# A change to a kernel

A Trainium2 kernel in raw Bass. Each change is traced through the code before it is run; then its result is given, and at the end why.

## The inputs

From the reference program:

~~~python
kernel_name = 'mk_gps_d1_gnn_r8_819f4f'
~~~

The reference program's inputs, by name, type and shape:

~~~text
x: float32 [6250, 256]
src: int32 [100000]
dst: int32 [100000]
L0_gnn_Wq: float32 [256, 256]
L0_gnn_Wk: float32 [256, 256]
L0_gnn_Wv: float32 [256, 256]
L0_gnn_Wo: float32 [256, 256]
L0_gnn_gamma: float32 [256]
L0_gnn_beta: float32 [256]
L0_mix_Wqkv: float32 [256, 768]
L0_mix_Wout: float32 [256, 256]
L0_mix_gamma: float32 [256]
L0_ffn_attention_mask: float32 [8, 1, 1, 512]
L0_ffn_wr: float32 [256, 1]
L0_ffn_br: float32 [1]
L0_ffn_w1: float32 [256, 1024]
L0_ffn_b1: float32 [1024]
L0_ffn_w2: float32 [1024, 256]
L0_ffn_b2: float32 [256]
~~~

## The kernel

This version passes the check below. Parts that the changes do not touch are left out, as marked.

~~~python
from contextlib import ExitStack
import numpy as np
import concourse.bass as bass
from concourse import mybir
F32 = mybir.dt.float32
BF16 = mybir.dt.bfloat16
I32 = mybir.dt.int32
ALU = mybir.AluOpType
ACT = mybir.ActivationFunctionType
AX = mybir.AxisListType.X
P = 128
N, D = 6250, 256
E = 100000
HEADS, DH = 8, 32
FF = 4 * D
NB = -(-N // P)
NLAST = N - (NB - 1) * P
TILES = -(-E // P)
ELAST = E - (TILES - 1) * P
GROUP = 16
QUADS = GROUP // 4
STEPS = -(-(TILES + NB - 1) // GROUP) * GROUP
TURNS = STEPS // GROUP
SROWS = -(-STEPS // P)
# ... lines 25 to 29 left out
HW = DH + 1
AW = HEADS * HW
# ... lines 32 to 36 left out
TAB_Q, TAB_OPEN, TAB_SHUT = range(3)
TABS = 3
class Tally:
    def __init__(self, eng, sem):
        self.eng, self.sem, self.base, self.n, self.turn, self.per = eng, sem, 0, 0, None, 0
# ... lines 42 to 44 left out
    def inc(self, ins):
        ins.then_inc(self.sem, 1)
        self.n += 1
    def wait(self):
        self.eng.wait_ge(self.sem, self.now())
    def link(self, ins):
        self.inc(ins)
        self.wait()
    def enter(self, turn, per):
        self.base, self.n, self.turn, self.per = self.base + self.n, 0, turn, per
    def leave(self, turns):
        assert self.n == self.per, (self.n, self.per)
        self.base, self.n, self.turn = self.base + turns * self.per, 0, None
# ... lines 58 to 90 left out
def prepare_phase(nc, m, a):
    X = m.arena[:, 0:NB * D].rearrange("p (b c) -> p b c", b=NB)
    take = Carver(m.arena, NB * D)
    by_step = lambda v: v.rearrange("p (r e) -> p r e", r=SROWS)
    ENDI, ENDF = take(SROWS, I32), take(SROWS)
    BELOW = take(SROWS * NB).rearrange("p (r b) -> p r b", r=SROWS)
    CUT, BLK, START = take(NB), take(NB), take(NB)
    SID, BF, TF, OFF = (take(SROWS) for _ in range(4))
    THIRD = [take(SROWS) for _ in range(3)]
    TI = take(SROWS, I32)
    TABF = take(TABS * SROWS).rearrange("p (k r) -> p k r", k=TABS)
    TABI = take(P, I32)
    PADI = take(P, I32)
    PASSED = take(SROWS * NB).rearrange("p (r b) -> p r b", r=SROWS)
    DROW, SROW, KEY, MASK, MASK2 = (by_step(take(SROWS * P)) for _ in range(5))
    DINT, SINT = (by_step(take(SROWS * P, I32)) for _ in range(2))
    RELB = by_step(take(SROWS * P // 2, BF16))
    EN = by_step(take(SROWS * 3))
    G = by_step(take(SROWS * 3 * GROUP))
    REF = by_step(take(SROWS * 4))
    BEFORE = by_step(take(SROWS * 3))
    CARRY, RELC = BEFORE[:, :, 1], take(SROWS)
    PI, LOWI, HIGHI = take(1, I32), take(1, I32), take(1, I32)
    LOW, HIGH, IS0, IS1, SIGN, EDGE = (take(1) for _ in range(6))
    ROWH = take(P)
    CT = by_step(take(SROWS * CW))
# ... lines 117 to 120 left out
    MK, MV, KV = (pair(n) for n in (D, D, KVW))
    QM, XB = three(D), three(D)
    XT = pair(D).rearrange("p u (k t) -> p u k t", k=2)
    QR = take(2 * HEADS).rearrange("p (s h) -> p s h", s=2)
    TOP, TOPT = take(D), take(2)
    DIAG = take(D).rearrange("p (k c) -> p k c", k=2)
# ... lines 127 to 140 stand in the diff
        tiles_known, rel_known, rel_out = (sem(n) for n in ("tiles_known", "rel_known", "rel_out"))
        tab_known, tab_turned, tab_made, tab_out = (sem(n) for n in ("tab_known", "tab_turned", "tab_made", "tab_out"))
        ends_known, ends_out, ends_back, chunk_known, chunk_out = (sem(n) for n in (
            "ends_known", "ends_out", "ends_back", "chunk_known", "chunk_out"))
        pad_made, x_zeroed, rows_placed = sem("pad_made"), sem("x_zeroed"), sem("rows_placed")
        xn_made, turned, xt_made, done = (sem(n) for n in ("p_xn", "p_turned", "p_xt", "p_done"))
# ... lines 147 to 149 left out
        kv_out, mix_out = ([m.sem(f"{n}{u}") for u in range(2)] for n in ("p_kvo", "p_mixo"))
        xb_out, qs_out = (three_sems(n) for n in ("p_xbo", "p_qso"))
        xb_made, ones_set = sem("p_xb"), sem("p_ones")
        top_turned, diag_made, spread = (sem(n) for n in ("p_topt", "p_diag", "p_spread"))
        block = ctx.enter_context(nc.Block())
        real = lambda b: 0 <= b < NB
# ... lines 156 to 161 stand in the diff
            for r in range(whole + 1):
# ... lines 163 to 180 stand in the diff
                    sp.dma_start(m.tab_d[:, :], TABI[0:TABS * SROWS, :]).then_inc(tab_out, 16)
                if s == 11:
                    sp.wait_ge(ends_known, 1)
                    sp.dma_start(m.ends_d[1:1 + SALL, :].rearrange("(r p) k -> p r k", p=P), EN,
                                 allow_slow_non_contiguous=True).then_inc(ends_out, 16)
                    sp.dma_start(m.ends_d[0:1, :], REF[0:1, 0, 0:3]).then_inc(ends_out, 16)
                if 0 <= s - 12 < SROWS:
# ... lines 188 to 191 left out
                if 0 <= s - 14 < SROWS:
                    r = s - 14
                    sp.wait_ge(ends_out, 32)
                    sp.dma_start(G[:, r, :], m.ends_d[1 + r * P:1 + (r + 1) * P, :]
                                 .rearrange("(o g x) k -> g o (x k)", o=1, x=GROUP)
                                 .broadcast_to([P // GROUP, GROUP, 3 * GROUP])).then_inc(ends_back, 16)
                    sp.dma_start(BEFORE[:, r, :], m.ends_d[r * P:(r + 1) * P, :]
                                 .rearrange("(o g x) k -> g o (x k)", o=1, x=GROUP)[:, :, 0:3]
                                 .broadcast_to([P // GROUP, GROUP, 3])).then_inc(ends_back, 16)
                if s == 22:
                    sp.wait_ge(tab_out, 16)
                    sp.dma_start(m.TAB[:, :], m.tab_d[:, :].rearrange("(k r) p -> k (r p)", k=TABS)).then_inc(tab_out, 16)
                if s == 28:
# ... lines 205 to 212 stand in the diff
                b = s - 1
                if real(b):
                    u = b % 2
                    sp.wait_ge(kv_copied, b + 1)
                    if b == 0:
# ... lines 218 to 223 left out
                if real(b):
                    u = b % 3
                    sp.wait_ge(xb_made, b + 1)
                    sp.dma_start(m.xb_d[b * P:(b + 1) * P, :], XB[:, u, :]).then_inc(xb_out[u], 16)
# ... lines 228 to 231 left out
            sp.wait_ge(rel_out, 16 * SROWS)
            sp.wait_ge(chunk_out, 16)
            for u in range(3):
                last = 16 * len(range(u, NB, 3))
                sp.wait_ge(xn_out[u], last)
                sp.wait_ge(xb_out[u], last)
# ... lines 238 to 243 left out
        def _(pool):
            nc.gpsimd.memset(PADI[0:2, :], 0).then_inc(pad_made, 1)
            pool.wait_ge(pad_made, 1)
            nc.gpsimd.memset(PADI[0:1, :], NB * P).then_inc(pad_made, 1)
            nc.gpsimd.iota(SID, pattern=[[P, SROWS]], base=0, channel_multiplier=1,
                           allow_small_or_imprecise_dtypes=True).then_inc(made, 1)
            nc.gpsimd.iota(BLK, pattern=[[1, NB]], base=0, channel_multiplier=0,
                           allow_small_or_imprecise_dtypes=True).then_inc(made, 1)
            nc.gpsimd.iota(START, pattern=[[P, NB]], base=0, channel_multiplier=0,
                           allow_small_or_imprecise_dtypes=True).then_inc(made, 1)
            nc.gpsimd.memset(m.ident[:, :], 0.0).then_inc(made, 1)
            nc.gpsimd.memset(m.ones[:, :], 1.0).then_inc(made, 1)
            nc.gpsimd.memset(m.upper[:, :], 1.0).then_inc(made, 1)
            nc.gpsimd.iota(m.iota_row[:, :], pattern=[[1, P]], base=0, channel_multiplier=0,
                           allow_small_or_imprecise_dtypes=True).then_inc(made, 1)
            nc.gpsimd.iota(m.iota_col[:, :], pattern=[[0, 1]], base=0, channel_multiplier=1,
                           allow_small_or_imprecise_dtypes=True).then_inc(made, 1)
            nc.gpsimd.iota(PI, pattern=[[0, 1]], base=0, channel_multiplier=1).then_inc(made, 1)
            nc.gpsimd.iota(ROWH, pattern=[[1, HEADS], [0, GROUP]], base=0, channel_multiplier=0,
                           allow_small_or_imprecise_dtypes=True).then_inc(made, 1)
            pool.wait_ge(made, 10)
            nc.gpsimd.affine_select(out=m.ident[:, :], in_=m.ident[:, :], compare_op=ALU.not_equal, fill=1.0,
                                    base=0, pattern=[[-1, P]], channel_multiplier=1).then_inc(made, 1)
            nc.gpsimd.affine_select(out=m.upper[:, :], in_=m.upper[:, :], compare_op=ALU.is_ge, fill=0.0,
# ... lines 268 to 308 stand in the diff
                (m.rows[:, 2, :], full(a.L0_mix_gamma)), (m.rows[:, 3, :], full(a.L0_ffn_b2)),
# ... lines 310 to 321 stand in the diff
                b = s
                if real(b):
                    u = b % 2
                    act.wait_ge(turned, b + 1)
                    need(act, done, b - 1)
                    nc.scalar.activation(XT[:, u, :, :], PX[:, u, 0:D].rearrange("p (k t) -> p k t", k=2), ACT.Copy).then_inc(xt_made, 1)
                b = s - 1
                if real(b):
# ... lines 330 to 334 left out
                    nc.scalar.activation(m.QA[:, b * AW + AW:b * AW + AW + D], PP[:, u, 0:D], ACT.Copy)
                    if b >= 2:
                        act.wait_ge(kv_out[u], b // 2 * 16)
                    nc.scalar.activation(KV[:, u, 0:D], PP[:, u, D:2 * D], ACT.Copy)
                    nc.scalar.activation(KV[:, u, D:KVW].rearrange("p (h w) -> p h w", w=HW)[:, :, 0:DH],
# ... lines 340 to 347 stand in the diff
                    nc.scalar.activation(QM[:, b % 3, :], QM[:, b % 3, :], ACT.Exp).then_inc(q_exp, 1)
# ... lines 349 to 366 stand in the diff
                    if 2 <= b - first_row < SROWS + 2:
                        pe.wait_ge(rows_placed, b - first_row - 1)
                    for k in range(2):
                        ins = nc.tensor.transpose(PX[:, u, k * P:(k + 1) * P], XN[:, b % 3, k * P:(k + 1) * P], m.ident[:, :])
                    r = b - first_row
                    if 0 <= r < SROWS:
                        n = min(P, STEPS - r * P)
                        pe.wait_ge(rel_known, 1)
                        for k, rows in enumerate((DROW, SROW)):
                            ins = nc.tensor.transpose(PX[:, u, D + k * P:D + k * P + n], rows[0:n, r, :], m.ident[0:n, 0:n])
                    ins.then_inc(turned, 1)
# ... lines 378 to 393 stand in the diff
            ins.then_inc(top_turned, 1)
            pe.wait_ge(diag_made, 2)
            for k in range(2):
                ins = nc.tensor.matmul(PX[:, 1, k * P:(k + 1) * P], m.ones[:, :], DIAG[:, k, :], start=True, stop=True)
            ins.then_inc(spread, 1)
        @block.vector
# ... lines 400 to 466 stand in the diff
                nc.vector.tensor_scalar(XN[:, u, :], X[:, b, :], m.stat[:, b, 0:1], m.rstd[:, b:b + 1],
                                        ALU.subtract, ALU.mult).then_inc(xn_made, 1)
            def query(b):
                u = b % 3
                dve.wait_ge(q_exp, b + 1)
                t.link(nc.vector.tensor_reduce(QR[:, 1, :], head(QM[:, u, :]), AX, ALU.add))
                t.link(nc.vector.reciprocal(QR[:, 1, :], QR[:, 1, :]))
                nc.vector.scalar_tensor_tensor(out=head(QM[:, u, :]), in0=head(QM[:, u, :]), scalar=SCALE,
                                               in1=over(QR[:, 1, :]), op0=ALU.mult, op1=ALU.mult).then_inc(q_made, 1)
            def tops(b):
# ... lines 477 to 480 left out
                t.link(nc.vector.tensor_reduce(QR[:, 0, :], q, AX, ALU.max))
                if b >= 3:
                    dve.wait_ge(qs_out[b % 3], b // 3 * 16)
                nc.vector.tensor_tensor(head(QM[:, b % 3, :]), q, over(QR[:, 0, :]), ALU.subtract).then_inc(q_sub, 1)
                dve.wait_ge(mk_copied, b + 1)
                need(dve, maxed, b)
                n = NLAST if b == NB - 1 else P
                nc.vector.tensor_tensor(TOP[0:n, :], TOP[0:n, :], MK[0:n, u, :], ALU.max).then_inc(maxed, 1)
            def place(r):
# ... lines 490 to 492 left out
                t.inc(nc.vector.tensor_copy(m.REL[:, r * P:r * P + n], PX[:, u, D:D + n]))
                nc.vector.tensor_copy(m.SRC[:, r * P:r * P + n], PX[:, u, D + P:D + P + n]).then_inc(rows_placed, 1)
            def rows_known():
                dve.wait_ge(rows_in, 32 * SROWS)
                t.inc(nc.vector.tensor_copy(SROW, SINT))
                t.link(nc.vector.tensor_copy(KEY, DINT))
                t.link(nc.vector.tensor_tensor(DROW, KEY, last1(OFF).broadcast_to([P, SROWS, P]), ALU.add))
# ... lines 500 to 504 left out
            def ends_of_rows():
                t.link(nc.vector.scalar_tensor_tensor(out=KEY, in0=KEY, scalar=1.0, in1=MASK, op0=ALU.add, op1=ALU.mult))
                t.link(nc.vector.tensor_scalar(KEY, KEY, -1.0, None, ALU.add))
                t.inc(nc.vector.tensor_copy(EN[:, :, 2], BF))
                t.inc(nc.vector.memset(REF, -2.0))
                t.link(nc.vector.tensor_copy(EN[:, :, 0:2], KEY[:, :, 0:P:P - 1]))
                dve.sem_inc(ends_known, 1)
            def cuts():
                t.inc(nc.vector.tensor_tensor(CT[:, :, CUT0 + 1:CUT0 + P], KEY[:, :, 1:P], KEY[:, :, 0:P - 1], ALU.not_equal))
            def neighbours():
                dve.wait_ge(ends_back, 32 * SROWS)
# ... lines 516 to 520 left out
                for k in range(4):
                    t.inc(nc.vector.tensor_tensor(
                        CT[:, :, EQ0 + k * 2 * GROUP:EQ0 + (k + 1) * 2 * GROUP].rearrange("p r (e x) -> p r e x", e=2), keys,
                        REF[:, :, k:k + 1].rearrange("p r (o e) -> p r o e", o=1).broadcast_to([P, SROWS, 2, GROUP]),
                        ALU.not_equal))
                t.inc(nc.vector.tensor_tensor(CT[:, :, EQC0:EQC0 + 4], REF, BEFORE[:, :, 1:2].broadcast_to([P, SROWS, 4]),
                                              ALU.not_equal))
                t.link(nc.vector.scalar_tensor_tensor(out=RELC, in0=G[:, :, 2], scalar=float(-P), in1=CARRY,
# ... lines 529 to 531 left out
            def pairs():
                t.link(nc.vector.tensor_tensor(CT[:, :, XA0:XA0 + P], m.iota_row[:, :].rearrange("p (o n) -> p o n", o=1)
                                               .broadcast_to([P, SROWS, P]), last1(RELC).broadcast_to([P, SROWS, P]), ALU.is_equal))
                nc.vector.tensor_scalar(CT[:, :, XA0:XA0 + P], CT[:, :, XA0:XA0 + P], SIGN, IS1, ALU.mult,
                                        ALU.add).then_inc(chunk_known, 1)
            spreads(0)
            invert(0)
# ... lines 539 to 548 stand in the diff
                    rows_inside()
                if s == 9:
                    ends_of_rows()
                if s == 11:
                    t.link(nc.vector.memset(CT, 0.0))
                if s == 12:
                    cuts()
                if 0 <= s - first_row - 1 < SROWS:
# ... lines 557 to 568 left out
            t.link(nc.vector.tensor_reduce(TOPT, PX[:, 0, 0:D].rearrange("p (k t) -> p k t", k=2), AX, ALU.max))
            for k in range(2):
                nc.vector.tensor_scalar(DIAG[:, k, :], m.ident[:, :], TOPT[:, k:k + 1], None, ALU.mult).then_inc(diag_made, 1)
            dve.wait_ge(spread, 1)
            t.link(nc.vector.tensor_copy(m.TOPB[:, :], PX[:, 1, 0:D]))
def edge_phase(nc, m, a):
# ... lines 575 to 580 left out
    ZERO = take(AW // 2, BF16)
    RAW, YM, AWAY, AT = take(4), take(HEADS), take(1), take(8)
    assert take.at <= m.arena.shape[1]
    CT = spare(3 * XA0).rearrange("p (u w) -> p u w", u=3)
# ... lines 585 to 598 left out
    with ExitStack() as ctx:
        sem = lambda n: m.sem(n)
# ... lines 601 to 652 left out
        def _(sp):
            def load_rel(i, h):
                sp.dma_start(REL[:, h, :, :], m.rel_rows[ds(i * GROUP + 8 * h, 8), :].rearrange("(o s) e -> o s e", o=1)
                             .broadcast_to([P, 8, P])).then_inc(rel_in[h], 16)
            def load_chunk(i, u):
                sp.dma_start(CT[:, u, :], m.chunk_d[ds(i * GROUP, GROUP), 0:XA0].rearrange("(o j) w -> o j w", o=1)
                             .broadcast_to([HEADS, GROUP, XA0])).then_inc(chunk_in[u], 16)
            def load_pairs(i):
                sp.dma_start(XA, m.chunk_d[ds(i * GROUP, GROUP), XA0:XA0 + P].rearrange("(o j) w -> o j w", o=1)
                             .broadcast_to([HEADS, GROUP, P])).then_inc(pairs_in, 16)
# ... lines 663 to 695 left out
        def _(pool):
            def turn(i, k, u):
                for q in range(QUADS):
                    if i >= 3:
                        pool.wait_ge(stepped, (i - 3) * GROUP + 4 * q + 4)
                    pool.sem_inc(passed, 1)
# ... lines 702 to 714 left out
        def _(act):
            def hots_t(i, q):
# ... lines 717 to 722 left out
                nc.scalar.activation(OHT[:, h, a:a + 4, :], OHT[:, h, a:a + 4, :], ACT.Relu, scale=-1.0,
                                     bias=m.ones[:, 0:1]).then_inc(hot_t[h], 1)
# ... lines 725 to 733 left out
            def hots(c, q):
                act.wait_ge(spaced, c * 8 + (4 * q - 4))
                a = 4 * (q - 2)
                nc.scalar.activation(OH[:, 1, a:a + 4, :], OH[:, 1, a:a + 4, :], ACT.Relu, scale=-1.0,
                                     bias=m.ones[:, 0:1]).then_inc(hot_b, 1)
            def ends_of(c, q):
                return step_values(nc, m, mybir.EngineType.Activation, TAB_SHUT, c * GROUP + 4 * q, 4, NB * AW * 4)
            def close(c, s, w):
                need(act, stepped, c * GROUP + s)
                need(act, shut, c * GROUP + s)
                nc.scalar.activation(m.QA[:, ds(w // 4, AW)], PA[:, ds(bank(w % 4), AW)], ACT.Copy).then_inc(shut, 1)
# ... lines 745 to 813 left out
        def _(pe):
# ... lines 815 to 841 left out
            def slot(grow, sums, at, to, extra, then_grow=None, then_sums=None):
                following = [None, None]
                ahead = 2 if grow and sums and sums[2] == 0 else 1
# ... lines 845 to 861 left out
            def turn_scores(c):
# ... lines 863 to 866 left out
                nc.tensor.transpose(PS_SC, SC, m.ident[:, :]).then_inc(sc_turned, 1)
# ... lines 868 to 930 left out
        def _(dve):
            def hots(c):
                need(dve, stepped, c * GROUP - 8)
                nc.vector.tensor_tensor(OH[:, 0, :, :], m.iota_row[:, :].rearrange("p (o n) -> p o n", o=1).broadcast_to([P, 8, P]),
                                        m.REL[:, ds(c * GROUP, 8)].rearrange("p (j o) -> p j o", o=1).broadcast_to([P, 8, P]),
                                        ALU.is_equal).then_inc(hot, 1)
# ... lines 937 to 941 left out
            def add_up(i, u, q):
# ... lines 943 to 945 left out
                nc.vector.tensor_reduce(SC.rearrange("p (h j) -> p j h", h=HEADS)[:, 4 * q:4 * q + 4, :],
                                        quad(u, q)[:, :, 0:D].rearrange("p j (h d) -> p j h d", d=DH), AX, ALU.add).then_inc(scored, 1)
            def weigh(c, u, q):
# ... lines 949 to 952 left out
                nc.vector.tensor_tensor(values, values, PS_EX.rearrange("p (h j o) -> p j h o", h=HEADS, o=1)[:, 4 * q:4 * q + 4, :, :]
                                        .broadcast_to([P, 4, HEADS, HW]), ALU.mult).then_inc(v_mulled, 1)
            def context_key(i):
                dve.wait_ge(mk_in, i * 16 + 16)
                need(dve, ctx_out, i)
                nc.vector.tensor_tensor(KX, MK, m.TOPB[:, :], ALU.subtract).then_inc(k_sub, 1)
# ... lines 959 to 962 left out
            def local_top(t, c, k, u):
                dve.wait_ge(sc_turned, c + 1)
                dve.wait_ge(chunk_in[u], k * 16 + 16)
                cut = CT[:, u, CUT0:CUT0 + P + 1]
# ... lines 967 to 971 left out
            def whole_top(t, c, u):
                dve.wait_ge(ends_spread, c + 1)
                cut = CT[:, u, CUT0:CUT0 + P + 1]
# ... lines 975 to 987 left out
                t.wait()
                dve.sem_inc(subbed, 1)
# ... lines 990 to 1061 left out
            t.wait()
# ... lines 1063 to 1070 left out
def output_phase(nc, m, a):
# ... lines 1072 to 1074 left out
    QI, NI, XB, BASE = (ring(4, D) for _ in range(4))
# ... lines 1076 to 1083 left out
    with ExitStack() as ctx:
        sem = lambda n: m.sem(n)
# ... lines 1086 to 1099 left out
        def _(sp):
# ... lines 1101 to 1105 left out
            def load_x(b):
                need(sp, summed, b - 3)
                sp.dma_start(XB[:, b % 4, :], m.xb_d[b * P:(b + 1) * P, :]).then_inc(xb_in[b % 4], 16)
# ... lines 1109 to 1125 left out
        def _(pool):
# ... lines 1127 to 1133 left out
            def add_x(b):
# ... lines 1135 to 1137 left out
                nc.gpsimd.tensor_tensor(YX[:, b % 3, :], YG[:, b % 3, :], XB[:, b % 4, :], ALU.add).then_inc(summed, 1)
# ... lines 1139 to 1145 left out
        def _(act):
# ... lines 1147 to 1157 left out
            def roots(t):
# ... lines 1159 to 1163 left out
                nc.scalar.activation(SD[:, t % 6, lo:hi], VAR[:, t % 6, lo:hi], ACT.Sqrt, bias=m.eps[:, :]).then_inc(rooted, 1)
# ... lines 1165 to 1168 left out
            def base(b):
                act.wait_ge(lined, 2 * b + 2)
                if b >= 4:
                    act.wait_ge(base_out[b % 4], b // 4 * 16)
                nc.scalar.activation(BASE[:, b % 4, :], X1(b), ACT.Identity, scale=LINE[:, b % 4, 1:2],
                                     bias=LINE[:, b % 4, 0:1]).then_inc(base_made, 1)
# ... lines 1175 to 1185 left out
        def _(pe):
# ... lines 1187 to 1215 left out
        def _(dve):
            t = Tally(dve, chain)
            def invert(c):
                lo, hi = (1 if c >= AHEAD else 2), (4 if c < NB else 2)
                dve.wait_ge(rooted, c + 1)
                nc.vector.reciprocal(SD[:, c % 6, lo:hi], SD[:, c % 6, lo:hi]).then_inc(inverted, 1)
                dve.wait_ge(inverted, c + 1)
            def scale(b):
                need(dve, summed, b - 2)
                nc.vector.scalar_tensor_tensor(out=YG[:, b % 3, :], in0=PO[:, b % 4, 0:D], scalar=SD[:, b % 6, 2:3],
                                               in1=m.rows[:, 0, :], op0=ALU.mult, op1=ALU.mult).then_inc(scaled, 1)
                nc.vector.scalar_tensor_tensor(out=PO[:, b % 4, D:2 * D], in0=PO[:, b % 4, D:2 * D], scalar=SD[:, b % 6, 3:4],
                                               in1=m.rows[:, 2, :], op0=ALU.mult, op1=ALU.mult).then_inc(scaled, 1)
# ... lines 1229 to 1251 left out
            nc.vector.reciprocal(RD, RD).then_inc(shares, 1)
# ... lines 1253 to 1257 left out
            dve.sem_inc(centred, 1)
# ... lines 1259 to 1272 left out
def feed_forward_phase(nc, m, a):
    KT = -(-KEEP // P)
# ... lines 1275 to 1296 left out
    with ExitStack() as ctx:
        sem = lambda n: m.sem(n)
        PH = ctx.enter_context(nc.psum_tensor("PFH", [P, 4, 512], F32))
        PY = ctx.enter_context(nc.psum_tensor("PFY", [P, 2, 512], F32))
        PX = ctx.enter_context(nc.psum_tensor("PFX", [P, 2, 512], F32))
        PS, PL = PX[:, 0, :], PX[:, 1, :]
        w_in, chain, counted, total, ties, tied, kept, ranked = (sem(n) for n in (
# ... lines 1304 to 1310 left out
        x_in, b_in, out_done = ([sem(f"{n}{b}") for b in range(4)] for n in ("f_x", "f_b", "f_out"))
        block = ctx.enter_context(nc.Block())
        @block.sync
        def _(sp):
            sp.dma_start(W1, a.L0_ffn_w1.rearrange("(k p) n -> p k n", p=P)).then_inc(w_in, 16)
            sp.dma_start(W2, a.L0_ffn_w2.rearrange("(c p) n -> p c n", p=P)).then_inc(w_in, 16)
        @block.gpsimd
        def _(pool):
# ... lines 1319 to 1321 left out
            def gather_x(i, n, first):
# ... lines 1323 to 1325 left out
                pool.sem_inc(passed, 1)
                for b in range(n):
                    gather(XG[:, b, :], m.xn2_d[:, :], IX[:, b:b + 1], x_in[b])
            def gather_base(i, b, first):
# ... lines 1330 to 1333 left out
                pool.sem_inc(passed, 1)
                gather(BG[:, b, :], a.out[:, :], IB[:, b:b + 1], b_in[b])
            def scatter(i, b, n):
# ... lines 1337 to 1339 left out
                pool.sem_inc(passed, 1)
# ... lines 1341 to 1360 left out
        def _(act):
            def copy_x(i, n):
                act.wait_ge(x_turned, i + 1)
                for k in range(2):
                    nc.scalar.activation(XT[:, k, 0:n], PX[:, k, 0:n], ACT.Copy).then_inc(x_copied, 1)
# ... lines 1366 to 1382 left out
        def _(pe):
            with pe.Fori(0, 8) as r:
                pe.wait_ge(counted, r + 1)
                nc.tensor.matmul(PS[:, 0:DIGIT - 1], m.ones[:, :], COUNT, start=True, stop=True).then_inc(total, 1)
# ... lines 1387 to 1389 left out
            nc.tensor.matmul(PS[:, 192:192 + NB], m.ones[:, :], TIE, start=True, stop=True).then_inc(tied, 1)
            pe.wait_ge(kept, 1)
            nc.tensor.matmul(PS[:, 256:256 + NB], m.upper[:, :], SEL, start=True, stop=True)
            nc.tensor.matmul(PS[:, 320:320 + NB], m.ones[:, :], SEL, start=True, stop=True).then_inc(ranked, 1)
# ... lines 1394 to 1439 left out
        def _(dve):
# ... lines 1441 to 1512 left out
            wide = lambda v: v.rearrange("p (b o) -> p b o", o=1).broadcast_to([P, NB, KT])
# ... lines 1514 to 1556 left out
def build_program(nc, a):
    m = Mem()
    with ExitStack() as ctx:
# ... lines 1560 to 1564 left out
        m.rows = sb("row_vectors", [P, 5, D])
        m.REL, m.SRC = sb("relative", [P, STEPS]), sb("source", [P, STEPS], I32)
        m.TAB = sb("step_tables", [TABS, SALL], I32)
        m.ident, m.ones, m.upper = sb("ident", [P, P]), sb("ones", [P, P]), sb("upper", [P, P])
        m.iota_row, m.iota_col = sb("iota_row", [P, P]), sb("iota_col", [P, 1])
        m.same_head, m.diag, m.pick = sb("same_head", [P, P]), sb("diag", [P, GROUP]), sb("pick", [P, 2, HEADS])
        m.stat, m.rstd = sb("stat", [P, NB, 2]), sb("rstd", [P, NB])
# ... lines 1572 to 1575 left out
        m.dst_rows, m.src_rows = dram("dst_rows", [TILES, P], I32), dram("src_rows", [TILES, P], I32)
# ... lines 1577 to 1582 left out
        for phase in (prepare_phase, edge_phase, output_phase, feed_forward_phase):
            used = []
            m.sem = lambda name: used.append(nc.alloc_semaphore(name)) or used[-1]
# ... lines 1586 to 1604 left out
~~~

## The check

Each version is built for the chip and then run in the instruction-level simulator with its race detector on. The run must end, and the outputs must be finite and agree with the reference within bounds. A version can fail by a data race, a semaphore race, a deadlock, NaN or inf, wrong values, a read of memory that it has not written, or a refusal by the build. The simulator fills memory that was never written with NaN and refuses most reads of bytes that still belong to an earlier tile.

## Change 1, to the kernel above

~~~diff
--- before.py
+++ after.py
@@ -127,14 +127,19 @@
     assert take.at <= m.arena.shape[1]
     last1 = lambda v: v.rearrange("p (r o) -> p r o", o=1)
     FULL = TILES - 1
-    PARTS = 7
-    each = NB // PARTS
+    sizes = [1, 2, 4] + [7] * (NB // 7 - 1)
+    PARTS = len(sizes)
+    begin = [sum(sizes[:g]) for g in range(PARTS + 1)]
+    assert begin[PARTS] == NB
+    part = [g for g in range(PARTS) for _ in range(sizes[g])]
+    ahead = [max(0, begin[g] - 5) if g > 2 else g - 1 for g in range(PARTS)]
     with ExitStack() as ctx:
         sem = lambda n: m.sem(n)
         three_sems = lambda n: [m.sem(f"{n}{u}") for u in range(3)]
         PX = ctx.enter_context(nc.psum_tensor("PX", [P, 2, 512], F32))
         PP = ctx.enter_context(nc.psum_tensor("PP", [P, 2, 6 * D], F32))
-        wp_in, w_in, e_in, rows_in, end_set, end_in = (sem(n) for n in ("wp_in", "w_in", "e_in", "rows_in", "end_set", "end_in"))
+        w_in, e_in, rows_in, end_set, end_in = (sem(n) for n in ("w_in", "e_in", "rows_in", "end_set", "end_in"))
+        wp_in = [sem(f"wp_in{g}") for g in range(3)]
         x_in = [sem(f"x_in{k}") for k in range(PARTS)]
         made, chain, counted, spread_set, stat_var, stat_std, stat_made = (sem(n) for n in (
             "const_made", "prep_chain", "counts_summed", "eps_set", "stat_var", "stat_std", "stat_made"))
@@ -156,6 +161,16 @@
         first_row = 9
         @block.sync
         def _(sp):
+            def rows(k):
+                if k < PARTS - 1:
+                    sp.dma_start(X[:, begin[k]:begin[k + 1], :],
+                                 a.x[begin[k] * P:begin[k + 1] * P, :].rearrange("(b p) c -> p b c", p=P)).then_inc(x_in[k], 16)
+                    return
+                sp.dma_start(X[:, begin[k]:NB - 1, :],
+                             a.x[begin[k] * P:(NB - 1) * P, :].rearrange("(b p) c -> p b c", p=P)).then_inc(x_in[k], 16)
+                sp.wait_ge(x_zeroed, 1)
+                sp.dma_start(X[0:NLAST, NB - 1, :], a.x[(NB - 1) * P:N, :]).then_inc(x_in[k], 16)
+            rows(0)
             sp.wait_ge(end_set, 1)
             ends = a.dst[0:FULL * P].rearrange("(t e) -> t e", e=P)[:, P - 1:P]
             whole = FULL // P
@@ -163,18 +178,18 @@
                 n = min(P, FULL - r * P)
                 sp.dma_start(ENDI[0:n, r:r + 1], ends[r * P:r * P + n, :],
                              allow_slow_non_contiguous=True).then_inc(end_in, 16)
-            def rows(k):
-                if k < PARTS - 1:
-                    sp.dma_start(X[:, k * each:(k + 1) * each, :],
-                                 a.x[k * each * P:(k + 1) * each * P, :].rearrange("(b p) c -> p b c", p=P)).then_inc(x_in[k], 16)
-                    return
-                sp.dma_start(X[:, k * each:NB - 1, :],
-                             a.x[k * each * P:(NB - 1) * P, :].rearrange("(b p) c -> p b c", p=P)).then_inc(x_in[k], 16)
-                sp.wait_ge(x_zeroed, 1)
-                sp.dma_start(X[0:NLAST, NB - 1, :], a.x[(NB - 1) * P:N, :]).then_inc(x_in[k], 16)
-            rows(0)
-            sp.wait_ge(wp_in, 16 * 6)
             rows(1)
+            rows(2)
+            cut = FULL * P
+            one = lambda v: v.rearrange("(o p) -> o p", o=1)
+            sp.dma_start(m.dst_rows[0:FULL, :], a.dst[0:cut].rearrange("(t p) -> t p", p=P)).then_inc(e_in, 16)
+            sp.dma_start(m.src_rows[0:FULL, :], a.src[0:cut].rearrange("(t p) -> t p", p=P)).then_inc(e_in, 16)
+            sp.dma_start(one(m.dst_rows[FULL, 0:ELAST]), one(a.dst[cut:E])).then_inc(e_in, 16)
+            sp.dma_start(one(m.src_rows[FULL, 0:ELAST]), one(a.src[cut:E])).then_inc(e_in, 16)
+            sp.wait_ge(pad_made, 2)
+            sp.dma_start(one(m.dst_rows[FULL, ELAST:P]), PADI[0:1, 0:P - ELAST]).then_inc(e_in, 16)
+            sp.dma_start(one(m.src_rows[FULL, ELAST:P]), PADI[1:2, 0:P - ELAST]).then_inc(e_in, 16)
+            rows(3)
             def tables(s):
                 if s == 6:
                     sp.wait_ge(tab_made, 1)
@@ -205,8 +220,8 @@
                     sp.wait_ge(chunk_known, 1)
                     sp.dma_start(m.chunk_d[:, :].rearrange("(r p) w -> p r w", p=P), CT).then_inc(chunk_out, 16)
             for s in range(NB + 4):
-                if s % 4 == 1 and s // 4 + 2 < PARTS:
-                    rows(s // 4 + 2)
+                if s % 4 == 1 and s // 4 + 4 < PARTS:
+                    rows(s // 4 + 4)
                 if real(s):
                     sp.wait_ge(xn_made, s + 1)
                     sp.dma_start(m.xn_d[s * P:(s + 1) * P, :], XN[:, s % 3, :]).then_inc(xn_out[s % 3], 16)
@@ -268,41 +283,36 @@
                                     base=0, pattern=[[1, P]], channel_multiplier=-1).then_inc(made, 1)
             pool.wait_ge(e_in, 96)
             pool.wait_ge(tiles_known, 1)
+            def base(b):
+                pool.wait_ge(x_in[part[b]], 32 if part[b] == PARTS - 1 else 16)
+                if b >= 3:
+                    pool.wait_ge(xb_out[b % 3], b // 3 * 16)
+                nc.gpsimd.tensor_tensor(XB[:, b % 3, :], X[:, b, :], m.rows[:, 1, :], ALU.add).then_inc(xb_made, 1)
             for r in range(SROWS):
                 for k, (out, rows) in enumerate(((DINT, m.dst_rows), (SINT, m.src_rows))):
                     nc.gpsimd.indirect_dma_start(
                         out=out[:, r, :], out_offset=None, in_=rows[:, :],
                         in_offset=bass.IndirectOffsetOnAxis(ap=TI[:, r:r + 1], axis=0)).then_inc(rows_in, 16)
-            pool.wait_ge(w_in, 16 * 9)
-            for b in range(NB):
-                if b % each == 0:
-                    pool.wait_ge(x_in[b // each], 32 if b // each == PARTS - 1 else 16)
-                if b >= 3:
-                    pool.wait_ge(xb_out[b % 3], b // 3 * 16)
-                nc.gpsimd.tensor_tensor(XB[:, b % 3, :], X[:, b, :], m.rows[:, 1, :], ALU.add).then_inc(xb_made, 1)
+                if r == 1:
+                    pool.wait_ge(w_in, 16 * 9)
+                if r:
+                    base(r - 1)
+            for b in range(SROWS - 1, NB):
+                base(b)
         @block.scalar
         def _(act):
-            cut = FULL * P
-            one = lambda v: v.rearrange("(o p) -> o p", o=1)
-            act.dma_start(m.dst_rows[0:FULL, :], a.dst[0:cut].rearrange("(t p) -> t p", p=P)).then_inc(e_in, 16)
-            act.dma_start(m.src_rows[0:FULL, :], a.src[0:cut].rearrange("(t p) -> t p", p=P)).then_inc(e_in, 16)
-            act.dma_start(one(m.dst_rows[FULL, 0:ELAST]), one(a.dst[cut:E])).then_inc(e_in, 16)
-            act.dma_start(one(m.src_rows[FULL, 0:ELAST]), one(a.src[cut:E])).then_inc(e_in, 16)
-            act.wait_ge(pad_made, 2)
-            act.dma_start(one(m.dst_rows[FULL, ELAST:P]), PADI[0:1, 0:P - ELAST]).then_inc(e_in, 16)
-            act.dma_start(one(m.src_rows[FULL, ELAST:P]), PADI[1:2, 0:P - ELAST]).then_inc(e_in, 16)
             full = lambda v: v.rearrange("(o c) -> o c", o=1).broadcast_to([P, D])
             mix = a.L0_mix_Wqkv.rearrange("(k p) n -> p k n", p=P)
-            for out, src in (
+            for n, (out, src) in enumerate((
                 (m.WP[:, :, 0:256], a.L0_gnn_Wq.rearrange("(k p) n -> p k n", p=P)),
                 (m.WP[:, :, 256:512], a.L0_gnn_Wk.rearrange("(k p) n -> p k n", p=P)),
                 (m.WP[:, :, 512:768], a.L0_gnn_Wv.rearrange("(k p) n -> p k n", p=P)),
                 (m.WP[:, :, 768:1024], mix[:, :, D:2 * D]),
                 (m.WP[:, :, 1024:1280], mix[:, :, 2 * D:3 * D]),
                 (m.WP[:, :, 1280:1536], mix[:, :, 0:D]),
-            ):
-                act.dma_start(out, src, allow_slow_non_contiguous=True).then_inc(wp_in, 16)
-            for out, src in (
+            )):
+                act.dma_start(out, src, allow_slow_non_contiguous=True).then_inc(wp_in[n // 2], 16)
+            behind = (
                 (m.Wo[:, :, :], a.L0_gnn_Wo.rearrange("(k p) n -> p k n", p=P)),
                 (m.Wout[:, :, :], a.L0_mix_Wout.rearrange("(k p) n -> p k n", p=P)),
                 (m.rows[:, 0, :], full(a.L0_gnn_gamma)), (m.rows[:, 1, :], full(a.L0_gnn_beta)),
@@ -310,12 +320,14 @@
                 (m.rows[:, 4, :], a.L0_ffn_wr.rearrange("c o -> o c").broadcast_to([P, D])),
                 (m.brc[:, :], a.L0_ffn_br.rearrange("(o c) -> o c", o=1).broadcast_to([P, 1])),
                 (m.b1c[:, :], a.L0_ffn_b1.rearrange("(k p) -> p k", p=P)),
-            ):
+            )
+            def load_behind(k):
+                out, src = behind[k]
                 act.dma_start(out, src, allow_slow_non_contiguous=True).then_inc(w_in, 16)
             def root(g):
                 act.wait_ge(spread_set, 1)
-                act.wait_ge(stat_var, each * (g + 1))
-                nc.scalar.activation(m.rstd[:, g * each:(g + 1) * each], m.stat[:, g * each:(g + 1) * each, 1], ACT.Sqrt,
+                act.wait_ge(stat_var, begin[g + 1])
+                nc.scalar.activation(m.rstd[:, begin[g]:begin[g + 1]], m.stat[:, begin[g]:begin[g + 1], 1], ACT.Sqrt,
                                      bias=m.eps[:, :]).then_inc(stat_std, 1)
             root(0)
             for s in range(NB + 3):
@@ -340,8 +352,12 @@
                                          PP[:, u, 2 * D:3 * D].rearrange("p (h d) -> p h d", d=DH), ACT.Copy).then_inc(kv_copied, 1)
                     need(act, maxed, b - 1)
                     nc.scalar.activation(MK[:, u, :], PP[:, u, 3 * D:4 * D], ACT.Copy).then_inc(mk_copied, 1)
-                if s % 5 == 2 and s // 5 + 1 < PARTS:
-                    root(s // 5 + 1)
+                for g in range(1, PARTS):
+                    if s == ahead[g] + (g > 2):
+                        root(g)
+                for k in range(3 * s, 3 * s + 3):
+                    if k < 9:
+                        load_behind(k)
                 b = s - 2
                 if real(b):
                     act.wait_ge(q_sub, b + 1)
@@ -349,18 +365,22 @@
             act.wait_ge(w_in, 16 * 9)
         @block.tensor
         def _(pe):
-            pe.wait_ge(counted, 1)
             pe.wait_ge(made, 12)
-            nc.tensor.matmul(PX[:, 0, 0:NB], m.ones[:, :], CUT, start=True, stop=True).then_inc(counted, 1)
-            pe.wait_ge(tab_known, 1)
-            nc.tensor.transpose(PX[0:TABS * SROWS, 1, 0:P], TABF.rearrange("p k r -> p (k r)"), m.ident[:, :]).then_inc(tab_turned, 1)
+            def early(b):
+                if b == 0:
+                    pe.wait_ge(counted, 1)
+                    nc.tensor.matmul(PX[:, 0, D:D + NB], m.ones[:, :], CUT, start=True, stop=True).then_inc(counted, 1)
+                if b == 1:
+                    pe.wait_ge(tab_known, 1)
+                    nc.tensor.transpose(PX[0:TABS * SROWS, 1, D:D + P], TABF.rearrange("p k r -> p (k r)"),
+                                        m.ident[:, :]).then_inc(tab_turned, 1)
             for s in range(NB + 1):
                 b = s
                 if real(b):
                     u = b % 2
-                    if b == 0:
+                    if b == 2:
                         pe.wait_ge(tiles_known, 1)
-                    if b == 1:
+                    if b == 3:
                         pe.wait_ge(tab_made, 1)
                     pe.wait_ge(xn_made, b + 1)
                     need(pe, xt_made, b - 1)
@@ -378,16 +398,17 @@
                 b = s - 1
                 if real(b):
                     u = b % 2
-                    if b == 0:
-                        pe.wait_ge(wp_in, 16 * 6)
                     pe.wait_ge(xt_made, b + 1)
                     need(pe, mk_copied, b - 1)
                     need(pe, q_sub, b - 1)
                     for g in range(3):
+                        if b == 0:
+                            pe.wait_ge(wp_in[g], 16 * 2)
                         for k in range(2):
                             ins = nc.tensor.matmul(PP[:, u, g * 512:(g + 1) * 512], XT[:, u, k, :],
                                                    m.WP[:, k, g * 512:(g + 1) * 512], start=(k == 0), stop=(k == 1))
                     ins.then_inc(done, 1)
+                    early(b)
             pe.wait_ge(maxed, NB)
             for k in range(2):
                 ins = nc.tensor.transpose(PX[:, 0, k * P:(k + 1) * P], TOP[:, k * P:(k + 1) * P], m.ident[:, :])
@@ -400,67 +421,69 @@
         def _(dve):
             t = Tally(dve, chain)
             wide = [P, SROWS, NB]
+            block_row = lambda v: v.rearrange("p (o b) -> p o b", o=1).broadcast_to(wide)
             nc.vector.memset(m.eps[:, :], EPS).then_inc(spread_set, 1)
             nc.vector.memset(ENDI, 4 * NB * P).then_inc(end_set, 1)
             nc.vector.memset(X[:, NB - 1, :], 0.0).then_inc(x_zeroed, 1)
             nc.vector.memset(KV[:, :, D:KVW].rearrange("p u (h w) -> p u h w", w=HW)[:, :, :, DH], 1.0).then_inc(ones_set, 1)
             t.inc(nc.vector.memset(TOP, -BIG))
-            dve.wait_ge(end_in, 16 * (FULL // P + 1))
-            dve.wait_ge(made, 3)
-            t.link(nc.vector.tensor_copy(ENDF, ENDI))
-            block_row = lambda v: v.rearrange("p (o b) -> p o b", o=1).broadcast_to(wide)
-            t.link(nc.vector.tensor_tensor(BELOW, last1(ENDF).broadcast_to(wide), block_row(START), ALU.is_lt))
-            nc.vector.tensor_reduce(CUT, BELOW.rearrange("p r b -> p b r"), AX, ALU.add).then_inc(counted, 1)
-            dve.wait_ge(counted, 2)
-            t.link(nc.vector.tensor_tensor(CUT, PX[:, 0, 0:NB], BLK, ALU.add))
-            t.link(nc.vector.tensor_tensor(PASSED, last1(SID).broadcast_to(wide), block_row(CUT), ALU.is_ge))
-            t.link(nc.vector.tensor_reduce(BF, PASSED[:, :, 1:NB], AX, ALU.add))
-            t.link(nc.vector.tensor_tensor(TF, SID, BF, ALU.subtract))
-            t.link(nc.vector.tensor_scalar(OFF, TF, float(TILES - 1), 4.0 * NB * P, ALU.is_gt, ALU.mult))
-            t.link(nc.vector.tensor_scalar(TF, TF, float(TILES - 1), None, ALU.min))
-            nc.vector.tensor_copy(TI, TF).then_inc(tiles_known, 1)
-            for k in range(3):
-                t.inc(nc.vector.tensor_reduce(THIRD[k], PASSED[:, :, 3 - k:NB:3], AX, ALU.add))
-            t.link(nc.vector.scalar_tensor_tensor(out=OFF, in0=BF, scalar=float(-P), in1=OFF, op0=ALU.mult, op1=ALU.add))
-            for k in range(3):
-                t.link(nc.vector.scalar_tensor_tensor(out=THIRD[k], in0=THIRD[k], scalar=-3.0, in1=BF, op0=ALU.mult, op1=ALU.add))
-            t.inc(nc.vector.tensor_scalar(TABF[:, TAB_Q, :], BF, 1.0, float(AW), ALU.add, ALU.mult))
-            t.inc(nc.vector.tensor_scalar(THIRD[1], THIRD[1], 1.0, 4.0, ALU.add, ALU.mult))
-            t.inc(nc.vector.tensor_scalar(THIRD[2], THIRD[2], 2.0, None, ALU.add))
-            t.wait()
-            t.inc(nc.vector.tensor_tensor(TABF[:, TAB_OPEN, :], THIRD[0], THIRD[1], ALU.add))
-            t.link(nc.vector.scalar_tensor_tensor(out=TABF[:, TAB_SHUT, :], in0=BF, scalar=4.0 * AW, in1=THIRD[2],
-                                                  op0=ALU.mult, op1=ALU.add))
-            dve.sem_inc(tab_known, 1)
-            dve.wait_ge(made, 12)
-            t.inc(nc.vector.tensor_scalar(LOWI, PI, GROUP - 1, None, ALU.bitwise_and))
-            t.link(nc.vector.tensor_scalar(HIGHI, PI, 4, None, ALU.arith_shift_right))
-            t.inc(nc.vector.tensor_copy(LOW, LOWI))
-            t.link(nc.vector.tensor_copy(HIGH, HIGHI))
-            t.inc(nc.vector.tensor_scalar(IS0, LOW, 0.0, None, ALU.is_equal))
-            t.link(nc.vector.tensor_scalar(IS1, LOW, 1.0, None, ALU.is_equal))
-            t.inc(nc.vector.tensor_scalar(SIGN, IS1, -2.0, 1.0, ALU.mult, ALU.add))
-            t.inc(nc.vector.tensor_scalar(m.diag[:, :], m.iota_row[:, 0:GROUP], LOW, None, ALU.is_equal))
-            t.inc(nc.vector.tensor_scalar(m.same_head[:, :], ROWH, HIGH, None, ALU.is_equal))
-            for k, which in enumerate((IS0, IS1)):
-                t.inc(nc.vector.tensor_scalar(m.pick[:, k, :], m.iota_row[:, 0:HEADS], HIGH, which, ALU.is_equal, ALU.mult))
-            dve.wait_ge(tab_turned, 1)
-            nc.vector.tensor_copy(TABI[0:TABS * SROWS, :], PX[0:TABS * SROWS, 1, 0:P]).then_inc(tab_made, 1)
+            def rows_before():
+                dve.wait_ge(end_in, 16 * (FULL // P + 1))
+                dve.wait_ge(made, 3)
+                t.link(nc.vector.tensor_copy(ENDF, ENDI))
+                t.link(nc.vector.tensor_tensor(BELOW, last1(ENDF).broadcast_to(wide), block_row(START), ALU.is_lt))
+                nc.vector.tensor_reduce(CUT, BELOW.rearrange("p r b -> p b r"), AX, ALU.add).then_inc(counted, 1)
+            def step_tables():
+                dve.wait_ge(counted, 2)
+                t.link(nc.vector.tensor_tensor(CUT, PX[:, 0, D:D + NB], BLK, ALU.add))
+                t.link(nc.vector.tensor_tensor(PASSED, last1(SID).broadcast_to(wide), block_row(CUT), ALU.is_ge))
+                t.link(nc.vector.tensor_reduce(BF, PASSED[:, :, 1:NB], AX, ALU.add))
+                t.link(nc.vector.tensor_tensor(TF, SID, BF, ALU.subtract))
+                t.link(nc.vector.tensor_scalar(OFF, TF, float(TILES - 1), 4.0 * NB * P, ALU.is_gt, ALU.mult))
+                t.link(nc.vector.tensor_scalar(TF, TF, float(TILES - 1), None, ALU.min))
+                nc.vector.tensor_copy(TI, TF).then_inc(tiles_known, 1)
+                for k in range(3):
+                    t.inc(nc.vector.tensor_reduce(THIRD[k], PASSED[:, :, 3 - k:NB:3], AX, ALU.add))
+                t.link(nc.vector.scalar_tensor_tensor(out=OFF, in0=BF, scalar=float(-P), in1=OFF, op0=ALU.mult, op1=ALU.add))
+                for k in range(3):
+                    t.link(nc.vector.scalar_tensor_tensor(out=THIRD[k], in0=THIRD[k], scalar=-3.0, in1=BF, op0=ALU.mult, op1=ALU.add))
+                t.inc(nc.vector.tensor_scalar(TABF[:, TAB_Q, :], BF, 1.0, float(AW), ALU.add, ALU.mult))
+                t.inc(nc.vector.tensor_scalar(THIRD[1], THIRD[1], 1.0, 4.0, ALU.add, ALU.mult))
+                t.inc(nc.vector.tensor_scalar(THIRD[2], THIRD[2], 2.0, None, ALU.add))
+                t.wait()
+                t.inc(nc.vector.tensor_tensor(TABF[:, TAB_OPEN, :], THIRD[0], THIRD[1], ALU.add))
+                t.link(nc.vector.scalar_tensor_tensor(out=TABF[:, TAB_SHUT, :], in0=BF, scalar=4.0 * AW, in1=THIRD[2],
+                                                      op0=ALU.mult, op1=ALU.add))
+                dve.sem_inc(tab_known, 1)
+                dve.wait_ge(made, 12)
+                t.inc(nc.vector.tensor_scalar(LOWI, PI, GROUP - 1, None, ALU.bitwise_and))
+                t.link(nc.vector.tensor_scalar(HIGHI, PI, 4, None, ALU.arith_shift_right))
+                t.inc(nc.vector.tensor_copy(LOW, LOWI))
+                t.link(nc.vector.tensor_copy(HIGH, HIGHI))
+                t.inc(nc.vector.tensor_scalar(IS0, LOW, 0.0, None, ALU.is_equal))
+                t.link(nc.vector.tensor_scalar(IS1, LOW, 1.0, None, ALU.is_equal))
+                t.inc(nc.vector.tensor_scalar(SIGN, IS1, -2.0, 1.0, ALU.mult, ALU.add))
+                t.inc(nc.vector.tensor_scalar(m.diag[:, :], m.iota_row[:, 0:GROUP], LOW, None, ALU.is_equal))
+                t.inc(nc.vector.tensor_scalar(m.same_head[:, :], ROWH, HIGH, None, ALU.is_equal))
+                for k, which in enumerate((IS0, IS1)):
+                    t.inc(nc.vector.tensor_scalar(m.pick[:, k, :], m.iota_row[:, 0:HEADS], HIGH, which, ALU.is_equal, ALU.mult))
+                dve.wait_ge(tab_turned, 1)
+                nc.vector.tensor_copy(TABI[0:TABS * SROWS, :], PX[0:TABS * SROWS, 1, D:D + P]).then_inc(tab_made, 1)
             head = lambda x: x.rearrange("p (h d) -> p h d", h=HEADS)
             over = lambda x: x.rearrange("p (h o) -> p h o", o=1).broadcast_to([P, HEADS, DH])
             def spreads(g):
                 dve.wait_ge(x_in[g], 32 if g == PARTS - 1 else 16)
-                for b in range(g * each, (g + 1) * each):
+                for b in range(begin[g], begin[g + 1]):
                     t.inc(nc.vector.bn_stats(BNST[:, b, :], X[:, b, :]))
                 t.wait()
-                for b in range(g * each, (g + 1) * each):
+                for b in range(begin[g], begin[g + 1]):
                     nc.vector.bn_aggr(m.stat[:, b, :], BNST[:, b, :]).then_inc(stat_var, 1)
             def invert(g):
                 dve.wait_ge(stat_std, g + 1)
-                nc.vector.reciprocal(m.rstd[:, g * each:(g + 1) * each], m.rstd[:, g * each:(g + 1) * each]).then_inc(stat_made, 1)
+                nc.vector.reciprocal(m.rstd[:, begin[g]:begin[g + 1]], m.rstd[:, begin[g]:begin[g + 1]]).then_inc(stat_made, 1)
             def normal(b):
                 u = b % 3
-                dve.wait_ge(stat_made, b // each + 1)
+                dve.wait_ge(stat_made, part[b] + 1)
                 if b >= 3:
                     dve.wait_ge(xn_out[u], b // 3 * 16)
                 need(dve, turned, b - 2)
@@ -539,10 +562,15 @@
             for s in range(NB + 3):
                 if real(s):
                     normal(s)
-                if s % 5 == 1 and s // 5 + 1 < PARTS:
-                    spreads(s // 5 + 1)
-                if s % 5 == 3 and s // 5 + 1 < PARTS:
-                    invert(s // 5 + 1)
+                for g in range(1, PARTS):
+                    if s == ahead[g]:
+                        spreads(g)
+                    if s == ahead[g] + 2 * (g > 2):
+                        invert(g)
+                if s == 0:
+                    rows_before()
+                if s == 1:
+                    step_tables()
                 if s == 7:
                     rows_known()
                 if s == 8:
~~~

### Trace

1. The hunks in order.
   - Sizes: `PARTS`, `begin`, `part` and `ahead` replace `each`, and `wp_in` becomes three semaphores.
   - SP: `rows(k)` uses `begin`, `rows(0)` moves before `end_set`, and `rows(1..3)` and the six `e_in` DMAs move onto SP.
   - SP loop: now issues `rows(s // 4 + 4)`.
   - Pool: `base(b)` is interleaved with the indirect loads.
   - ACT: `wp_in[n // 2]`, `load_behind` spread over the loop, and `root(g)` timed by `ahead`.
   - PE: the counts matmul and the table transpose move into `early(b)`, called inside the loop, with output at column D of `PX`. The gates on `tiles_known` and `tab_made` move to b == 2 and b == 3.
   - DVE: the prologue becomes `rows_before()` and `step_tables()`, called at s == 0 and s == 1. `spreads` and `invert` are timed by `ahead`.

2. Constants. NB = 49, NLAST = 106, TILES = 782, ELAST = 32, STEPS = 832, SROWS = 7. `sizes` = [1,2,4] + six 7s, so PARTS = 9 and the sum is 49, which satisfies the assert. `begin` = 0,1,3,7,14,21,28,35,42,49. `ahead` = -1,0,1,2,9,16,23,30,37.

3. Does the X load cover every block? SP issues parts 0 to 3 up front, then parts 4 to 8 at s = 1, 5, 9, 13, 17. Part 8 loads blocks 42..47 and the 106-row tail after `x_zeroed`, giving 32. `spreads(8)` waits for 32 and runs at s = 37. The cover is complete.

4. Are the edge loads safe on SP? The PADI DMAs follow `sp.wait_ge(pad_made, 2)`. All six increment `e_in`, and Pool waits for 96. `end_set` comes from the second memset of DVE, which nothing gates. Nothing stops SP here.

5. Weights: n // 2 gives two DMAs each to `wp_in[0..2]`. PE waits for 32 on group g, whose 512 columns are exactly those two loads. The full total is awaited, as the Trainium skill requires in its DMA page. For `w_in`, ACT issues k = 0..2 at s = 0, 3..5 at s = 1 and 6..8 at s = 2. Pool waits for 144 at r == 1, so it depends on ACT reaching the end of s = 2.

6. Statistics at the first trips. DVE: `spreads(0)`, `invert(0)`, with `root(0)` on ACT before its loop. DVE s = 0: `normal(0)` makes xn_made = 1, `spreads(1)` takes stat_var to 3, and `invert(1)` waits for stat_std 2. ACT at s = 0 waits for turned 1, copies XT, then runs `root(1)` on stat_var 3. PE needs made 12 (Pool, ungated) and xn_made 1 for turned 1. All of that exists, so `invert(1)` passes. DVE then runs `rows_before()`: end_in 112 arrives from SP, and counted becomes 1.

7. DVE s = 1: `normal(1)` waits for stat_made 2 and sets xn_made = 2. `spreads(2)` takes stat_var to 7. `invert(2)` waits for stat_std 3, from `root(2)` on ACT at s = 1, which follows the evacuation of block 0. That evacuation needs done 1. PE at s = 1 waits for xn_made 2, transposes block 1, multiplies block 0 and sets done = 1. So `root(2)` runs and `invert(2)` passes.

8. PE then calls `early(0)`: counted 1 is present, and the matmul writes `PX[:, 0, D:D + NB]` (bank 0, columns 256..304). Could this collide with the ACT read of bank 0? PE has waited for xt_made 1, so that read is complete. counted becomes 2.

9. DVE s = 1, `step_tables()`: counted 2 passes, CUT is formed, and tiles_known becomes 1. The next PE write to bank 0 is the transpose of block 2, gated by `pe.wait_ge(tiles_known, 1)`, so the CUT read is ordered against it. `TABF` is filled, `dve.sem_inc(tab_known, 1)` follows, and made 12 passes. The function then ends with
   `dve.wait_ge(tab_turned, 1)`
   before the copy to TABI. This wait is inside `step_tables`, so DVE stays in s = 1 until it is met.

10. Who increments tab_turned? Only the transpose in `early(b)` under `if b == 1:`. `early(b)` is called after `ins.then_inc(done, 1)` in the part with `b = s - 1`, so b == 1 means PE trip s = 2. At the top of that trip b = s = 2, and PE runs, in order, `pe.wait_ge(tiles_known, 1)` (met) and `pe.wait_ge(xn_made, b + 1)`, that is xn_made >= 3.

11. Can xn_made reach 3? It is incremented once per `normal(b)`. `normal(0)` and `normal(1)` have run, so the value is 2. `normal(2)` is at DVE trip s = 2, after `step_tables()` returns. DVE waits for tab_turned, whose producer lies behind the PE wait for xn_made 3, and that producer lies behind DVE. Each engine's waits are taken in program order, so nothing gets around them. The cycle is closed. In the old code the table transpose stood before the PE loop, so no such edge existed.

12. Does another engine break it? ACT at s = 2 waits for turned 3, which PE has not issued. SP at s = 2 waits for xn_made 3. Pool waits at r == 1 for w_in 144, whose last three loads ACT issues only after its turned wait. None of these increments xn_made or tab_turned, so all five engines stop.

13. Does anything fail earlier? `base(b)` has not run by then. The rstd slices of `root` and `invert` are ordered by stat_std. TI is read by Pool after tiles_known. The new PSUM columns 256..383 fit the 512-column bank. No race or refusal appears before the stop; lines 330 to 334 are left out, but they could add only waits or writes to the evacuation, not the missing transpose.

14. Weighing: the cycle between `dve.wait_ge(tab_turned, 1)` in trip 1 and `pe.wait_ge(xn_made, 3)` in trip 2 exists on every schedule, and nothing certain precedes it. The forecast is a deadlock.

Verdict before the run: it deadlocks (chance of passing: 3 in 100).

### Result

The version deadlocked.

~~~text
DeadlockException: Deadlock detected!
simulate(): machine quiescent with 17 timeline(s) still parked — deadlock:
  core 0 I-1633: parked on SemWait { wait: SyncWait { sync_type: semaphore, id: 139, ant_name: Some("p_xn"), wait_mode: sem_ge_imm, wait_value: Some(3), wait_reg: None }, receive_overhead_ns: 12 }
  core 0 I-2380: parked on SemWait { wait: SyncWait { sync_type: semaphore, id: 128, ant_name: Some("tab_turned"), wait_mode: sem_ge_imm, wait_value: Some(1), wait_reg: None }, receive_overhead_ns: 7 }
  core 0 I-713: parked on SemWait { wait: SyncWait { sync_type: semaphore, id: 100, ant_name: Some("w_in"), wait_mode: sem_ge_imm, wait_value: Some(144), wait_reg: None }, receive_overhead_ns: 8 }
[cut]
~~~

## Trying a fix

Steps 9 to 11 found it: I-1633 is PE wanting p_xn 3, I-2380 is DVE wanting tab_turned 1; Pool's w_in 144 (I-713) follows, and the message is cut. The TABI copy and its wait must come after `normal(2)`, which keeps `early(b)` where the change put it.

~~~diff
--- before.py
+++ after.py
@@ -468,4 +468,5 @@
                 for k, which in enumerate((IS0, IS1)):
                     t.inc(nc.vector.tensor_scalar(m.pick[:, k, :], m.iota_row[:, 0:HEADS], HIGH, which, ALU.is_equal, ALU.mult))
+            def table_rows():
                 dve.wait_ge(tab_turned, 1)
                 nc.vector.tensor_copy(TABI[0:TABS * SROWS, :], PX[0:TABS * SROWS, 1, D:D + P]).then_inc(tab_made, 1)
@@ -572,4 +573,6 @@
                 if s == 1:
                     step_tables()
+                if s == 2:
+                    table_rows()
                 if s == 7:
                     rows_known()
~~~

In trip 2 `normal(2)` raises xn_made to 3 before `table_rows()` waits, so PE can reach `early(1)`; its xt_made 2 comes from ACT trip 1. PE overwrites that bank only at block 3, behind tab_made, and SP reads TABI at s == 6. The new risk is a second stall hidden so far, say Pool's gathers held behind `base` until `rows_known()` at trip 7, where left-out SP lines matter; it looks unlikely. Chance of passing: 87 in 100.

The patched version passed the check.

The run confirms that the stall is gone and that no other fault shows in the simulator; the patched version was not run on a chip. The patch cures the fault: both hunks belong to one move of the TABI copy from trip 1 to trip 2, and nothing of the change is given up. Another place, not run, is PE: `early(1)` ahead of trip 2's `xn_made` wait, but behind a wait for `xt_made` 2.

## Why change 1 failed

The rule comes from the code: a wait is unsatisfiable if an increment that it cannot do without stands behind a wait that needs, directly or through other queues, the waiting queue's later work. Before the change, PE's table transpose stood ahead of its loop and needed nothing from `normal(b)`. The Trainium skill's page on debugging hangs names unsatisfiable semaphore waits as a cause of hangs, so a chip would hang too; not run.

The trace in hindsight. Steps 9 to 11 decided it. Step 5 is slightly false: "it depends on ACT reaching the end of s = 2". `load_behind` stands before the `b = s - 2` block with its `q_sub` wait, so only that earlier point of trip 2 is needed. Step 1 is also slightly false where it moves `rows(1..3)` onto SP: SP issued those loads before the change too, and only the six `e_in` DMAs came over, from ACT.

Step 12's "SP at s = 2 waits for xn_made 3" rests on left-out lines. If b is still s - 1 at `sp.wait_ge(xb_made, b + 1)`, SP is parked in trip 1, because `xb_made` is 0. The cycle does not depend on this. Step 13's absence of earlier faults also rests partly on left-out lines, though the run reported the deadlock, and the patched version passed.

To carry over. When straight-line setup is folded into software-pipelined loops on several engines, write down, for each wait that moved or whose increments moved, the trip of the increments that it needs and every wait ahead of them. Then check that none needs, directly or through other engines, work the waiting engine issues only later.
